# Respreading the expert tiles over all 32 steps of an iteration, with a lagged down projection, a mixture hand-off that crosses iterations, and double-buffered gate columns

A Trainium2 kernel in raw Bass, reviewed for correctness before it was run.

## The reference

~~~python
import numpy as np
import jax
import jax.numpy as jnp
def _softmax(x, axis=-1):
    return jax.nn.softmax(x, axis=axis)
def _gelu(x):
    return jax.nn.gelu(x, approximate=True)
def _silu(x):
    return jax.nn.silu(x)
def _sigmoid(x):
    return jax.nn.sigmoid(x)
def _layernorm(x, axis=-1, eps=1e-05):
    m = jnp.mean(x, axis=axis, keepdims=True)
    v = jnp.var(x, axis=axis, keepdims=True)
    return (x - m) / jnp.sqrt(v + eps)
def _scatter_add(tgt, idx, src, axis=0):
    return tgt.at[idx].add(src)
def _segment_sum(src, seg, n):
    return jax.ops.segment_sum(src, seg, n)
kernel_name = 'mk_prb_d1_jaxref_r8_69503d'
def setup_inputs(seed: int=0):
    np.random.seed(seed)
    _w = jnp.asarray
    def _L0_attn_setup():
        import jax, jax.numpy as jnp
        import numpy as np
        EPS = 1e-06
        N_HEADS = 16
        def _inner(x, y):
            return -x[..., 0] * y[..., 0] + jnp.sum(x[..., 1:] * y[..., 1:], axis=-1)
        def _project(x):
            sp = jnp.clip(x[..., 1:], -8.0, 8.0)
            x0 = jnp.sqrt(1.0 + jnp.sum(sp ** 2, axis=-1, keepdims=True) + EPS)
            return jnp.concatenate([x0, sp], axis=-1)
        def _exp_map(x, v):
            vx = _inner(v, x)[..., None]
            v_tan = v + vx * x
            v_ns = jnp.maximum(_inner(v_tan, v_tan), 0.0)
            v_n = jnp.minimum(jnp.sqrt(v_ns + EPS)[..., None], 5.0)
            res = jnp.cosh(v_n) * x + jnp.sinh(v_n) * v_tan / (v_n + EPS)
            return _project(res)
        def _log_map(x, y):
            y = _project(y)
            xy = jnp.minimum(_inner(x, y)[..., None], -(1.0 + EPS))
            d = jnp.maximum(jnp.arccosh(jnp.maximum(-xy, 1.0 + EPS)), 0.001)
            direc = y + xy * x
            dn = jnp.sqrt(jnp.maximum(_inner(direc, direc), EPS))[..., None]
            return d * direc / (dn + EPS)
        key = jax.random.key(seed)
        ks = jax.random.split(key, 5)
        B, T, d = (2, 128, 128)
        x = jax.random.normal(ks[0], (B, T, d), dtype=jnp.float32)
        s = 0.02
        Wq = jax.random.normal(ks[1], (d, d), dtype=jnp.float32) * s
        Wk = jax.random.normal(ks[2], (d, d), dtype=jnp.float32) * s
        Wv = jax.random.normal(ks[3], (d, d), dtype=jnp.float32) * s
        Wo = jax.random.normal(ks[4], (d, d), dtype=jnp.float32) * s
        return {'x': x, 'Wq': Wq, 'Wk': Wk, 'Wv': Wv, 'Wo': Wo}
    _L0_attn_in = _L0_attn_setup()
    def _L0_ffn_setup():
        import jax, jax.numpy as jnp
        import numpy as np
        TOP_K = 2
        key = jax.random.key(seed)
        k0, k1, k2, k3, k4 = jax.random.split(key, 5)
        B, S, H, I, E = (4, 256, 128, 352, 8)
        s_h = 1.0 / np.sqrt(H)
        s_i = 1.0 / np.sqrt(I)
        return {'x': jax.random.normal(k0, (B, S, H), jnp.float32), 'w_router': jax.random.normal(k1, (E, H), jnp.float32) * s_h, 'w_gate': jax.random.normal(k2, (E, I, H), jnp.float32) * s_h, 'w_up': jax.random.normal(k3, (E, I, H), jnp.float32) * s_h, 'w_down': jax.random.normal(k4, (E, H, I), jnp.float32) * s_i}
    _L0_ffn_in = _L0_ffn_setup()
    _d = {'L0_attn_x': _L0_attn_in['x'], 'L0_attn_Wq': _L0_attn_in['Wq'], 'L0_attn_Wk': _L0_attn_in['Wk'], 'L0_attn_Wv': _L0_attn_in['Wv'], 'L0_attn_Wo': _L0_attn_in['Wo'], 'L0_ffn_w_router': _L0_ffn_in['w_router'], 'L0_ffn_w_gate': _L0_ffn_in['w_gate'], 'L0_ffn_w_up': _L0_ffn_in['w_up'], 'L0_ffn_w_down': _L0_ffn_in['w_down']}
    _x0 = _d['L0_attn_x']
    _d['L0_attn_x'] = jax.random.normal(jax.random.fold_in(jax.random.key(seed), 1), (4, 1024, 128), dtype=_x0.dtype)
    del _x0
    return _d
def reference(L0_attn_x, L0_attn_Wq, L0_attn_Wk, L0_attn_Wv, L0_attn_Wo, L0_ffn_w_router, L0_ffn_w_gate, L0_ffn_w_up, L0_ffn_w_down):
    def _L0_attn_ref(x, Wq, Wk, Wv, Wo):
        import jax, jax.numpy as jnp
        import numpy as np
        EPS = 1e-06
        N_HEADS = 16
        def _inner(x, y):
            return -x[..., 0] * y[..., 0] + jnp.sum(x[..., 1:] * y[..., 1:], axis=-1)
        def _project(x):
            sp = jnp.clip(x[..., 1:], -8.0, 8.0)
            x0 = jnp.sqrt(1.0 + jnp.sum(sp ** 2, axis=-1, keepdims=True) + EPS)
            return jnp.concatenate([x0, sp], axis=-1)
        def _exp_map(x, v):
            vx = _inner(v, x)[..., None]
            v_tan = v + vx * x
            v_ns = jnp.maximum(_inner(v_tan, v_tan), 0.0)
            v_n = jnp.minimum(jnp.sqrt(v_ns + EPS)[..., None], 5.0)
            res = jnp.cosh(v_n) * x + jnp.sinh(v_n) * v_tan / (v_n + EPS)
            return _project(res)
        def _log_map(x, y):
            y = _project(y)
            xy = jnp.minimum(_inner(x, y)[..., None], -(1.0 + EPS))
            d = jnp.maximum(jnp.arccosh(jnp.maximum(-xy, 1.0 + EPS)), 0.001)
            direc = y + xy * x
            dn = jnp.sqrt(jnp.maximum(_inner(direc, direc), EPS))[..., None]
            return d * direc / (dn + EPS)
        B, T, d = x.shape
        h = N_HEADS
        dh = d // h
        mu = jnp.zeros((d,), dtype=x.dtype).at[0].set(1.0)
        v = _log_map(mu, x)
        def proj_h(w):
            hh = w.reshape(B, T, h, dh)
            sp = jnp.clip(hh[..., 1:], -5.0, 5.0)
            x0 = jnp.sqrt(1.0 + jnp.sum(sp ** 2, axis=-1, keepdims=True) + EPS)
            return jnp.transpose(jnp.concatenate([x0, sp], axis=-1), (0, 2, 1, 3))
        q = proj_h(v @ Wq.T)
        k = proj_h(v @ Wk.T)
        vv = jnp.transpose((v @ Wv.T).reshape(B, T, h, dh), (0, 2, 1, 3))
        sc = (-jnp.einsum('bhqi,bhki->bhqk', q[..., :1], k[..., :1]) + jnp.einsum('bhqc,bhkc->bhqk', q[..., 1:], k[..., 1:])) / dh ** 0.5
        at = jax.nn.softmax(sc, axis=-1)
        out = jnp.einsum('bhqk,bhkc->bhqc', at, vv)
        out = jnp.transpose(out, (0, 2, 1, 3)).reshape(B, T, d)
        return _project(_exp_map(mu, out @ Wo.T))
    def _L0_ffn_ref(x, w_router, w_gate, w_up, w_down):
        import jax, jax.numpy as jnp
        import numpy as np
        TOP_K = 2
        B, S, H = x.shape
        E = w_router.shape[0]
        xf = x.reshape(-1, H)
        logits = jnp.einsum('th,eh->te', xf, w_router)
        probs = jax.nn.softmax(logits, axis=-1)
        topw, topi = jax.lax.top_k(probs, TOP_K)
        topw = topw / jnp.sum(topw, axis=-1, keepdims=True)
        onehot = (topi[..., None] == jnp.arange(E)).astype(x.dtype)
        combine = jnp.einsum('tk,tke->te', topw, onehot)
        gate = jax.nn.silu(jnp.einsum('th,eih->eti', xf, w_gate))
        up = jnp.einsum('th,eih->eti', xf, w_up)
        down = jnp.einsum('eti,ehi->eth', gate * up, w_down)
        out = jnp.einsum('eth,te->th', down, combine)
        return out.reshape(B, S, H)
    x = L0_attn_x
    xn = _layernorm(x, axis=-1)
    x = x + _L0_attn_ref(xn, L0_attn_Wq, L0_attn_Wk, L0_attn_Wv, L0_attn_Wo) + _L0_ffn_ref(xn, L0_ffn_w_router, L0_ffn_w_gate, L0_ffn_w_up, L0_ffn_w_down)
    return x
_drawn_inputs = setup_inputs
def setup_inputs(seed=0):
    import zlib
    import numpy as np
    out = dict(_drawn_inputs(seed))
    spreads = {}
    factors = {'L0_attn_Wq': 25.891, 'L0_attn_Wk': 25.079, 'L0_attn_Wv': 8.0, 'L0_attn_Wo': 8.0}
    for name, (base, spread) in spreads.items():
        noise = np.random.default_rng([zlib.crc32(name.encode()), seed]).standard_normal(out[name].shape)
        drawn = base * np.exp(spread * noise) if base else spread * noise
        out[name] = jnp.asarray(drawn.astype(out[name].dtype))
    for name, factor in factors.items():
        out[name] = (out[name] * factor).astype(out[name].dtype)
    return out
~~~

## The kernel before

This version passed the check below.

Parts that the change does not touch are left out, as marked.

~~~python
from contextlib import ExitStack
import numpy as np
import concourse.bass as bass
from concourse import mybir
F32 = mybir.dt.float32
F32R = mybir.dt.float32r
F16 = mybir.dt.float16
I32 = mybir.dt.int32
ALU = mybir.AluOpType
ACT = mybir.ActivationFunctionType
AX = mybir.AxisListType
P = 128
def wait(eng, sem, value):
    if isinstance(value, int) and value <= 0:
        return
    eng.wait_ge(sem, value)
class Count:
    def __init__(self, eng, sem):
        self.eng, self.sem, self.base, self.n = eng, sem, 0, 0
    def then(self, ins):
        self.n += 1
        ins.then_inc(self.sem, 1)
        self.eng.wait_ge(self.sem, self.base + self.n)
def hyperbolic_attention_moe(nc, x, wq, wk, wv, wo, w_router, w_gate, w_up, w_down, out):
    B, T, D = x.shape
    E, I, _ = w_gate.shape
    H = 16
    DH = D // H
    SUB = T // P
    NT = B * SUB
    HG = 4
    NG = H // HG
    BLK = 512
    NB = B * T // BLK
    FT = E * I // P
    KT = T // P
    EPS = 1e-6
    LN_EPS = 1e-5
    QK_SCALE = 256.0
    SCORE_SCALE = float(DH) ** -0.5 / (QK_SCALE * QK_SCALE)
    SHIFT = 62.0
    assert D == P and DH == 8 and T == 1024 and E * I % P == 0 and NB == 8
    ROWS_E = P // E
    assert I == ROWS_E * FT
    queries_dram = nc.dram_tensor("queries_dram", [B, NG, P, T], F16).ap()
    keys_dram = nc.dram_tensor("keys_dram", [B, NG, P, T], F16).ap()
    combine_dram = nc.dram_tensor("combine_dram", [E, NT, P], F32).ap()
    x_in = x.rearrange("b (p a) d -> b p (a d)", p=P)
    out_view = out.rearrange("b (p a) d -> b p (a d)", p=P)
    def cols(start, n):
        return slice(start, start + n) if isinstance(start, int) else bass.ds(start, n)
    with ExitStack() as ctx:
        def sem(name):
            return ctx.enter_context(nc.semaphore(name))
        def sb(name, shape, dt, scope=ctx):
            return scope.enter_context(nc.sbuf_tensor(name, shape, dt))
# ... lines 57 to 66 left out
        bank = [ctx.enter_context(nc.psum_tensor(f"bank{i}", [P, 2 * BLK], F32)) for i in range(4)]
# ... lines 68 to 75 left out
        with ExitStack() as scope:
# ... lines 77 to 79 left out
            @block.sync
            def _(sp):
                for n, w in enumerate((wq, wk, wv, wo)):
                    sp.dma_start(raw_small[:, n * D:(n + 1) * D], w).then_inc(small_loaded, 16)
                sp.dma_start(raw_router[:, :], w_router).then_inc(small_loaded, 16)
                for b in range(B):
                    sp.dma_start(x_all[:, b * SUB * D:(b + 1) * SUB * D], x_in[b]).then_inc(x_loaded, 16)
                for w, k in ((w_gate, "gate"), (w_up, "up")):
                    sp.dma_start(raw[k][:, :], w.rearrange("e i h -> (e i) h").rearrange(
# ... lines 89 to 144 left out
        with ExitStack() as scope:
# ... lines 146 to 163 left out
            QKT_HALF = (5, 6, 7, 2)
            rt = sq[:, 0:6 * NT * E].rearrange("p (k n) -> p k n", k=6)
            @block.vector
            def _(dve):
# ... lines 168 to 196 left out
                with dve.Fori(0, B) as b:
# ... lines 198 to 215 left out
                    cols = bass.ds(b * T, T)
                    nc.vector.tensor_copy(xT_hi[:, cols], tokT[:, :]).then_inc(y_ready, 1)
                    dve.wait_ge(y_ready, 2 * (b + 1))
                    nc.vector.tensor_tensor(xT_lo[:, cols], tokT[:, :], xT_hi[:, cols].bitcast(F32),
# ... lines 220 to 269 left out
                NCH = 10
# ... lines 271 to 273 left out
                GH = SUB * H
# ... lines 275 to 309 left out
            def _(act):
                logs = Count(act, log_ready)
                def seed(kind, src, dst):
                    if kind == "sqrt":
                        logs.then(nc.scalar.activation(dst, src, ACT.Ln))
# ... lines 315 to 320 left out
                with act.Fori(0, B) as b:
                    act.wait_ge(tok_transposed, b + 1)
                    act.wait_ge(split_done, b + 1)
                    act.wait_ge(logits_done, b + 1)
                    nc.scalar.activation(tokT[:, :], bank[0][:, :], ACT.Copy).then_inc(tokT_ready, 1)
                    act.wait_ge(logits_done, b + 2)
                    nc.scalar.activation(logits[:, bass.ds(b * SUB, SUB), :],
# ... lines 328 to 336 left out
                nc.scalar.activation(combineT[:, :, :].rearrange("p h t -> p (h t)"), half(2)[:, 0:2 * P],
                                     ACT.Copy).then_inc(combineT_copied, 1)
                act.wait_ge(f_ready, 1)
                logs_before = logs.n
                def project(b):
                    act.wait_ge(tok_transposed, B + 1 + b)
                    act.wait_ge(split_done, B + 1)
                    act.wait_ge(logits_done, B + 1)
                    nc.scalar.activation(tokT[:, :], bank[0][:, :], ACT.Copy).then_inc(tokT_ready, 1)
                    act.wait_ge(raw_used, b + 1)
                    for a in range(SUB):
# ... lines 348 to 350 left out
                        nc.scalar.activation(qk_raw[:, :, a, :],
                                             src[:, 0:2 * D].rearrange("p (w d) -> p w d", w=2),
                                             ACT.Copy, scale=f_t).then_inc(qkv_copied, 1)
                        v_dst = v_all[:, cols(b * (NG * SUB * 32), NG * SUB * 32)].rearrange(
                            "p (g a c) -> p g a c", g=NG, a=SUB)[:, :, a, :]
                        nc.scalar.activation(v_dst, src[:, 2 * D:3 * D].rearrange("p (g c) -> p g c", g=NG),
                                             ACT.Copy, scale=f_t).then_inc(qkv_copied, 1)
                def time_seed(b):
                    act.wait_ge(seed_asked, 6 + 1 + b)
                    seed("sqrt", root[:, 1, :], root[:, 2, :])
                def copy_transposes(b):
                    act.wait_ge(qk_stored, 32 * (b + 1))
                    for n in range(0, 2 * NG, 2):
                        act.wait_ge(qkT_done, 2 * NG * b + n + 2)
                        nc.scalar.activation(qkT[:, n // NG, n % NG, :], half(QKT_HALF[n % 4]).bitcast(F16),
                                             ACT.Copy).then_inc(qkT_by_act, 1)
                project(0)
                with act.Fori(0, B - 1) as b:
# ... lines 369 to 385 left out
            def _(pe):
# ... lines 387 to 413 left out
                def project(b):
# ... lines 415 to 420 left out
                    for a in range(SUB):
                        pe.wait_ge(qkv_copied, 2 * (SUB * b + a) + 2)
                        nc.tensor.matmul(half(3 + a % 2)[:, 0:3 * D], tokT[:, a * P:(a + 1) * P],
                                         wqkvT[:, :], start=True, stop=True).then_inc(qkv_done, 1)
                def transpose_parts(b):
                    pe.wait_ge(parts_ready, b + 1)
# ... lines 427 to 441 left out
            @block.sync
            def _(sp):
                sp.wait_ge(combineT_copied, 1)
                for h in range(2):
                    sp.dma_start(combine_dram[:, h * (NT // 2):(h + 1) * (NT // 2), :].rearrange(
                        "e t p -> t e p"), combineT[:, h, :]).then_inc(combine_stored, 16)
                with sp.Fori(0, B) as b:
                    sp.wait_ge(qkT_by_act, NG * (b + 1) + 2)
                    sp.wait_ge(qkT_by_dve, NG * (b + 1) + 2)
                    for w, dram in enumerate((queries_dram, keys_dram)):
                        sp.dma_start(dram[bass.ds(b, 1)].rearrange("o g p t -> p (o g) t"),
                                     qkT[:, w, :, :]).then_inc(qk_stored, 16)
                sp.wait_ge(combine_stored, 32)
                sp.wait_ge(qk_stored, 32 * (B + 1))
        w_transposed = sem("w_transposed")
        w_hi_ready = sem("w_hi_ready")
# ... lines 458 to 461 left out
        with ExitStack() as scope:
            block = scope.enter_context(nc.Block())
            @block.tensor
            def _(pe):
                pe.wait_ge(experts_loaded, 48)
                for n, (kind, f0, m) in enumerate(groups):
                    wait(pe, w_evacuated, n - 7)
                    for j in range(m):
                        f = f0 + j
                        src = raw[kind][:, f::FT] if kind == "down" else raw[kind][:, f * P:(f + 1) * P]
                        mm = nc.tensor.transpose(half(n % 8)[:, j * P:(j + 1) * P], src, ident[:, :])
                    mm.then_inc(w_transposed, 1)
            @block.scalar
            def _(act):
                for n, (kind, f0, m) in enumerate(groups):
                    act.wait_ge(w_transposed, n + 1)
                    nc.scalar.activation(w_hi[kind][:, f0 * P:(f0 + m) * P], half(n % 8)[:, 0:m * P],
                                         ACT.Copy).then_inc(w_hi_ready, 1)
            @block.vector
            def _(dve):
                for n, (kind, f0, m) in enumerate(groups):
                    part = slice(f0 * P, (f0 + m) * P)
                    dve.wait_ge(w_hi_ready, n + 1)
                    nc.vector.tensor_tensor(w_lo[kind][:, part], half(n % 8)[:, 0:m * P],
                                            w_hi[kind][:, part].bitcast(F32), ALU.subtract
                                            ).then_inc(w_evacuated, 1)
        STEPS = 4 * KT
        UNITS = 4
        tile_at = {(f * 27) // FT: f for f in range(FT)}
        UNIT_T_AT = {2: 3, 10: 0, 18: 1, 26: 2}
        FINISH_T_AT, FINISH_O_AT, FFN_COPY_AT, FFN_T_AT = 4, 6, 28, 29
        FINISH_EXP_AT = 10
        FINISH_LINKS = 38
        def work_uses(kind):
            uses = []
            for s in range(STEPS):
                if s in UNIT_T_AT and (s != 2 or kind > 0):
                    uses.append(("unit", UNIT_T_AT[s]))
                if kind > 1 and s == FINISH_T_AT:
                    uses.append(("finishT", 0))
                if kind > 1 and s == FINISH_O_AT:
                    uses.append(("finishO", 0))
                if s == FFN_T_AT:
                    uses.append(("ffnT", 0))
                if s in tile_at:
                    uses.append(("tile", tile_at[s]))
            return uses
        USES = [work_uses(k) for k in range(3)]
        def work_base(i):
            if isinstance(i, int) and i < 2:
                return len(USES[0]) * i
            return len(USES[0]) + len(USES[1]) + (i - 2) * len(USES[2])
        def work_index(i, what, k=0):
            kind = min(i, 2) if isinstance(i, int) else 2
            return work_base(i) + USES[kind].index((what, k))
        slot_loaded = [sem(f"slot_loaded{g}") for g in range(2)]
        values_ready = [sem(f"values_ready{g}") for g in range(2)]
# ... lines 519 to 527 left out
        gate_done = sem("gate_done")
        work_free = sem("work_free")
        tanh_done = sem("tanh_done")
        combined = sem("combined")
        up_done = sem("up_done")
        up_free = sem("up_free")
        hidden_hi_ready = sem("hidden_hi_ready")
        h_ready = sem("h_ready")
        down_done = sem("down_done")
        ffn_copied = sem("ffn_copied")
        ffn_transposed = sem("ffn_transposed")
        finish_in = sem("finish_in")
        finish_transposed = sem("finish_transposed")
# ... lines 541 to 544 left out
        out_ready = sem("out_ready")
        out_stored = sem("out_stored")
        with ExitStack() as scope:
            q_slot = [sb(f"q_slot{g}", [P, T], F16, scope) for g in range(2)]
            k_slot = [sb(f"k_slot{g}", [P, T], F16, scope) for g in range(2)]
            v_slot = [sb(f"v_slot{g}", [P, KT, HG, 32], F32, scope) for g in range(2)]
            probs = [raw[k][:, 0:HG * BLK] for k in ("gate", "up")]
            tanh_g = [raw[k][:, HG * BLK:(HG + 1) * BLK] for k in ("gate", "up")]
            silu_g, silu_c, hidden, outT, ffn_out = (raw["down"][:, k * BLK:(k + 1) * BLK] for k in range(5))
            gate_cols = sb("gate_cols", [P, BLK], F32, scope)
            hidden_hi = [sb(f"hidden_hi{k}", [P, BLK], F32R, scope) for k in range(2)]
            hidden_lo = [sb(f"hidden_lo{k}", [P, BLK], F32R, scope) for k in range(2)]
            rden = sb("rden", [P, 4 * HG], F32, scope)
            fin_in = sb("fin_in", [P, 4, D], F32, scope)
            fin_T = sb("fin_T", [D, BLK], F32, scope)
            att = sb("att", [P, 4, D], F32, scope)
            fin_sq = sb("fin_sq", [P, 4, D - 1], F32, scope)
            shift = sb("shift", [P, 1], F32, scope)
            fs = sb("fs", [P, 8, 4], F32, scope)
            block = scope.enter_context(nc.Block())
            pv_ps, work_ps, up_ps, down_ps = half(4), half(5), half(6), half(7)
            queries_u = queries_dram.rearrange("b g p t -> (b g) p t")
            keys_u = keys_dram.rearrange("b g p t -> (b g) p t")
            @block.sync
            def _(sp):
                def load_gates(j):
                    for e in range(E):
                        src = combine_dram[e].rearrange("t p -> (t p)")[cols(j * BLK, BLK)]
                        sp.dma_start(gate_cols[e * ROWS_E:(e + 1) * ROWS_E, :],
                                     src.partition_broadcast(ROWS_E)).then_inc(gates_loaded, 16)
                def load_slot(j, g):
                    for dst, src in ((q_slot[g], queries_u), (k_slot[g], keys_u)):
                        sp.dma_start(dst[:, :], src[cols(2 * j + g, 1)].rearrange("o p t -> p (o t)")
                                     ).then_inc(slot_loaded[g], 16)
                def store(n):
                    sp.wait_ge(out_ready, n + 1)
                    sp.dma_start(out_view[cols(n // 2, 1), :, cols((n % 2) * BLK, BLK)].rearrange(
                        "o p c -> p (o c)"), att[:, :, :].rearrange("p a d -> p (a d)")
                                 ).then_inc(out_stored, 16)
                def iteration(i, loads, stores):
                    if loads:
                        sp.wait_ge(pv_done, STEPS * i + STEPS // 2)
                        load_slot(i + 1, 0)
                    if stores:
                        store(i - 2)
                    if loads:
                        sp.wait_ge(combined, FT * (i + 1))
                        load_gates(i + 1)
                        sp.wait_ge(pv_done, STEPS * i + STEPS)
                        load_slot(i + 1, 1)
                load_slot(0, 0)
                load_gates(0)
                load_slot(0, 1)
                iteration(0, True, False)
                iteration(1, True, False)
                with sp.Fori(2, NB - 1) as i:
                    iteration(i, True, True)
                iteration(NB - 1, False, True)
                store(NB - 2)
                store(NB - 1)
                sp.wait_ge(out_stored, 16 * (NB + 1))
            @block.gpsimd
            def _(pool):
                def fill_values(j, g):
                    src = v_all[:, cols((2 * j + g) * SUB * 32, SUB * 32)].rearrange(
                        "p (a h c) -> p (a h) c", a=SUB, c=DH)
                    nc.gpsimd.tensor_copy(v_slot[g][:, :, :, :].rearrange("p a h c -> p (a h) c")[:, :, 0:DH],
# ... lines 612 to 626 left out
                for g in range(2):
                    fill_values(0, g)
                def iteration(i, fills, finishes):
                    if finishes:
                        pool.wait_ge(work_free, work_index(i, "unit", 3) + 1)
                        gather_heads(i - 2)
                    if fills:
                        for g in range(2):
                            pool.wait_ge(pv_done, STEPS * i + STEPS // 2 * (g + 1))
                            fill_values(i + 1, g)
                iteration(0, True, False)
                iteration(1, True, False)
                with pool.Fori(2, NB - 1) as i:
                    iteration(i, True, True)
                iteration(NB - 1, False, True)
                pool.wait_ge(work_free, work_base(NB) + 1)
                gather_heads(NB - 2)
                gather_heads(NB - 1)
            @block.scalar
            def _(act):
                def iteration(i, finish):
                    for s in range(STEPS):
                        n = STEPS * i + s
                        for pr in range(2):
                            act.wait_ge(scores_done, 2 * n + pr + 1)
                            if pr == 0:
                                wait(act, pv_done, n - 1)
                            nc.scalar.activation(probs[s % 2][:, pr * 2 * BLK:(pr + 1) * 2 * BLK],
                                                 bank[pr][:, :], ACT.Exp, bias=shift[:, 0:1],
                                                 scale=SCORE_SCALE).then_inc(exp_done, 1)
                        if finish and s == FINISH_T_AT:
                            act.wait_ge(finish_transposed, i - 2 + 2)
                            nc.scalar.activation(fin_T[:, :], work_ps, ACT.Copy).then_inc(work_free, 1)
                        if finish and s == FINISH_EXP_AT:
                            exp_v(i - 2)
                        if s in tile_at:
                            f = tile_at[s]
                            act.wait_ge(gate_done, FT * i + f + 1)
                            wait(act, combined, FT * i + f - 1)
                            nc.scalar.activation(tanh_g[f % 2][:, :], work_ps, ACT.Tanh, scale=0.5
                                                 ).then_inc(tanh_done, 1)
                        if s == FFN_COPY_AT:
                            act.wait_ge(down_done, FT * (i + 1))
                            wait(act, ffn_transposed, i)
                            nc.scalar.activation(ffn_out[:, :], down_ps, ACT.Copy).then_inc(ffn_copied, 1)
                def exp_v(n):
                    act.wait_ge(finish_exp_asked, n + 1)
                    nc.scalar.activation(fs[:, 4, :], fs[:, 2, :], ACT.Exp).then_inc(finish_exp_ready, 1)
                act.wait_ge(shift_ready, 1)
                iteration(0, False)
                iteration(1, False)
                with act.Fori(2, NB) as i:
                    iteration(i, True)
                for n in (NB - 2, NB - 1):
                    act.wait_ge(finish_transposed, n + 2)
                    nc.scalar.activation(fin_T[:, :], work_ps, ACT.Copy).then_inc(work_free, 1)
                    exp_v(n)
            @block.vector
            def _(dve):
                chain = Count(dve, finish_chain)
                def expert_tile(i, f):
                    n = FT * i + f
                    dve.wait_ge(tanh_done, n + 1)
                    nc.vector.scalar_tensor_tensor(silu_g[:, :], tanh_g[f % 2][:, :], 1.0, work_ps,
                                                   ALU.add, ALU.mult).then_inc(work_free, 1)
                    dve.wait_ge(work_free, work_index(i, "tile", f) + 1)
                    if f == 0:
                        dve.wait_ge(gates_loaded, 16 * E * (i + 1))
                    nc.vector.tensor_tensor(silu_c[:, :], silu_g[:, :], gate_cols[:, :], ALU.mult
                                            ).then_inc(combined, 1)
                    dve.wait_ge(combined, n + 1)
                    dve.wait_ge(up_done, n + 1)
                    nc.vector.tensor_tensor(hidden[:, :], silu_c[:, :], up_ps, ALU.mult
                                            ).then_inc(up_free, 1)
                    dve.wait_ge(up_free, n + 1)
                    wait(dve, down_done, n - 1)
                    nc.vector.tensor_copy(hidden_hi[f % 2][:, :], hidden[:, :]).then_inc(hidden_hi_ready, 1)
                    dve.wait_ge(hidden_hi_ready, n + 1)
# ... lines 705 to 707 left out
                def copy_unit(i, q):
                    dve.wait_ge(pv_done, STEPS * i + KT * (q + 1))
                    wait(dve, unit_transposed, UNITS * i + q)
                    nc.vector.tensor_copy(outT[:, :], pv_ps).then_inc(unit_copied, 1)
                def divide_unit(i, q, use):
                    dve.wait_ge(unit_transposed, UNITS * i + q + 1)
                    heads = work_ps.rearrange("p (g c) -> p g c", c=32)
                    nc.vector.reciprocal(rden[:, :], heads[:, :, DH]).then_inc(den_ready, 1)
                    dve.wait_ge(den_ready, UNITS * i + q + 1)
                    at = (2 * i + q // 2) * SUB * 32 + (q % 2) * 4 * 32
                    dst = v_all[:, cols(at, 4 * 32)].rearrange("p (g c) -> p g c", c=DH)
                    nc.vector.tensor_tensor(dst, heads[:, :, 0:DH],
                                            rden[:, :].unsqueeze(2).to_broadcast([P, 4 * HG, DH]),
                                            ALU.mult).then_inc(work_free, 1)
                def root(dst, v, half_v, seed):
                    chain.then(nc.vector.tensor_scalar(half_v, v, 0.5, None, ALU.mult))
# ... lines 724 to 731 left out
                att_sp, wide = att[:, :, 1:D], [P, 4, D]
                def finish(n, k, use):
                    if k == 0:
                        dve.wait_ge(finish_o, n + 1)
                        dve.wait_ge(out_stored, 16 * (n + 1))
                        nc.vector.tensor_copy(att[:, :, :].rearrange("p a d -> p (a d)"), work_ps
                                              ).then_inc(work_free, 1)
                        dve.wait_ge(work_free, use + 1)
                    elif k == 1:
                        chain.then(nc.vector.tensor_tensor(fin_sq[:, :, :], att_sp, att_sp, ALU.mult))
# ... lines 742 to 752 left out
                    elif k == 5:
# ... lines 754 to 757 left out
                        chain.then(nc.vector.scalar_tensor_tensor(fs[:, 5, :], fs[:, 5, :], 0.5, fs[:, 3, :],
                                                                  ALU.mult, ALU.mult))
                    elif k == 6:
                        chain.then(nc.vector.tensor_tensor(
                            att[:, :, :], att[:, :, :], fs[:, 5, :].unsqueeze(2).to_broadcast(wide),
                            ALU.mult))
                    elif k == 7:
                        chain.then(nc.vector.tensor_scalar(att[:, :, :], att[:, :, :], 8.0, -8.0,
                                                           ALU.min, ALU.max))
                    elif k == 8:
                        chain.then(nc.vector.tensor_tensor(fin_sq[:, :, :], att_sp, att_sp, ALU.mult))
                    elif k == 9:
                        chain.then(nc.vector.tensor_reduce(fs[:, 0, :], fin_sq[:, :, :], AX.X, ALU.add))
                        chain.then(nc.vector.tensor_scalar(fs[:, 0, :], fs[:, 0, :], 1.0, EPS, ALU.add,
                                                           ALU.add))
                    elif k == 10:
                        root(fs[:, 1, :], fs[:, 0, :], fs[:, 6, :], fs[:, 7, :])
                        chain.then(nc.vector.tensor_copy(att[:, :, 0], fs[:, 1, :]))
                    elif k == 11:
                        nc.vector.tensor_tensor(att[:, :, :].rearrange("p a d -> p (a d)"),
                                                att[:, :, :].rearrange("p a d -> p (a d)"),
                                                x_all[:, cols(n * BLK, BLK)], ALU.add
                                                ).then_inc(out_ready, 1)
                def iteration(i, prev, fin):
                    for s in range(STEPS):
                        if s == 0 and prev:
                            copy_unit(i - 1, UNITS - 1)
                        if s in UNIT_T_AT and (s != 2 or prev):
                            q = UNIT_T_AT[s]
                            divide_unit(i - 1 if s == 2 else i, q, None)
                        if fin and FINISH_O_AT <= s < FINISH_O_AT + 12:
                            finish(i - 2, s - FINISH_O_AT,
                                   work_index(i, "finishO") if s == FINISH_O_AT else None)
                        if s == FFN_T_AT:
                            dve.wait_ge(ffn_transposed, i + 1)
                            x_blk = x_all[:, cols(i * BLK, BLK)]
                            nc.vector.tensor_tensor(x_blk, work_ps, x_blk, ALU.add).then_inc(work_free, 1)
                        if s in (8, 16, 24):
                            copy_unit(i, s // 8 - 1)
                        if s in tile_at:
                            expert_tile(i, tile_at[s])
                iteration(0, False, False)
                iteration(1, True, False)
                assert chain.n == 0
                with dve.Fori(2, NB) as i:
                    chain.base = (i - 2) * FINISH_LINKS
                    iteration(i, True, True)
                assert chain.n == FINISH_LINKS, chain.n
                chain.base = (NB - 3) * FINISH_LINKS
                copy_unit(NB - 1, UNITS - 1)
                divide_unit(NB - 1, UNITS - 1, None)
                for j, n in enumerate((NB - 2, NB - 1)):
                    for k in range(12):
                        finish(n, k, work_base(NB) + 2 + 2 * j)
            @block.tensor
            def _(pe):
                def scores(i, s):
                    g, qh, kt = s // 16, s // 8 % 2, s % 8
                    n = STEPS * i + s
                    if s % 16 == 0:
                        pe.wait_ge(slot_loaded[g], 32 * (i + 1))
                    for pr in range(2):
                        wait(pe, exp_done, 2 * n + pr - 1)
                        for j in range(2):
                            rows = slice(32 * (2 * pr + j), 32 * (2 * pr + j) + 32)
                            mm = nc.tensor.matmul(bank[pr][:, j * BLK:(j + 1) * BLK],
                                                  k_slot[g][rows, kt * P:(kt + 1) * P],
                                                  q_slot[g][rows, qh * BLK:(qh + 1) * BLK],
                                                  start=True, stop=True)
                        mm.then_inc(scores_done, 1)
                def weighted_values(i, s):
                    g, q, kt = s // 16, s // 8, s % 8
                    n = STEPS * i + s
                    pe.wait_ge(exp_done, 2 * n + 2)
                    if s % 16 == 0:
                        pe.wait_ge(values_ready[g], i + 1)
                        if isinstance(i, int) and i == 0:
                            pe.wait_ge(slots_zeroed, 4)
                    if kt == 0:
                        wait(pe, unit_copied, UNITS * i + q)
                    for h in range(HG):
                        mm = nc.tensor.matmul(pv_ps[32 * h:32 * h + 32, :], v_slot[g][:, kt, h, :],
                                              probs[s % 2][:, h * BLK:(h + 1) * BLK],
                                              start=(kt == 0), stop=(kt == KT - 1))
                    mm.then_inc(pv_done, 1)
                def split_product(dst, w, rows, hi, lo, first=True, last=True):
                    nc.tensor.matmul(dst, w_hi[w][:, rows], hi, start=first, stop=False)
                    nc.tensor.matmul(dst, w_hi[w][:, rows], lo, start=False, stop=False)
                    return nc.tensor.matmul(dst, w_lo[w][:, rows], hi, start=False, stop=last)
                def down(i, f):
                    pe.wait_ge(h_ready, FT * i + f + 1)
                    if f == 0:
                        wait(pe, ffn_copied, i)
                    split_product(down_ps, "down", slice(f * P, (f + 1) * P), hidden_hi[f % 2][:, :],
                                  hidden_lo[f % 2][:, :], f == 0, f == FT - 1).then_inc(down_done, 1)
                def expert_tile(i, f):
                    rows, c = slice(f * P, (f + 1) * P), cols(i * BLK, BLK)
                    wait(pe, work_free, work_index(i, "tile", f))
                    split_product(work_ps, "gate", rows, xT_hi[:, c], xT_lo[:, c]).then_inc(gate_done, 1)
                    wait(pe, up_free, FT * i + f)
                    split_product(up_ps, "up", rows, xT_hi[:, c], xT_lo[:, c]).then_inc(up_done, 1)
                    if f > 0:
                        down(i, f - 1)
                def four_transposes(src):
                    for a in range(4):
                        mm = nc.tensor.transpose(work_ps[:, a * P:(a + 1) * P], src[:, a * P:(a + 1) * P],
                                                 ident[:, :])
                    return mm
                def transpose_unit(i, q, use):
                    pe.wait_ge(unit_copied, UNITS * i + q + 1)
                    wait(pe, work_free, use)
                    four_transposes(outT).then_inc(unit_transposed, 1)
                def transpose_finish(n, use):
                    pe.wait_ge(finish_in, NG * (n + 1))
                    wait(pe, work_free, use)
                    four_transposes(fin_in[:, :, :].rearrange("p a d -> p (a d)")
                                    ).then_inc(finish_transposed, 1)
                def project_finish(n, use):
                    wait(pe, work_free, use)
                    for a in range(4):
                        mm = nc.tensor.matmul(work_ps[:, a * P:(a + 1) * P], fin_T[:, a * P:(a + 1) * P],
                                              woT[:, :], start=True, stop=True)
                    mm.then_inc(finish_o, 1)
                def iteration(i, prev, fin):
                    for s in range(STEPS):
                        scores(i, s)
                        if s in UNIT_T_AT and (s != 2 or prev):
                            q = UNIT_T_AT[s]
                            transpose_unit(i - 1 if s == 2 else i, q, work_index(i, "unit", q))
                        if fin and s == FINISH_T_AT:
                            transpose_finish(i - 2, work_index(i, "finishT"))
                        if fin and s == FINISH_O_AT:
                            project_finish(i - 2, work_index(i, "finishO"))
                        if s == FFN_T_AT:
                            pe.wait_ge(ffn_copied, i + 1)
                            wait(pe, work_free, work_index(i, "ffnT"))
                            four_transposes(ffn_out).then_inc(ffn_transposed, 1)
                        if s > 0:
                            weighted_values(i, s - 1)
                        if s in tile_at:
                            expert_tile(i, tile_at[s])
                        if s == FFN_COPY_AT - 1:
                            down(i, FT - 1)
                    weighted_values(i, STEPS - 1)
                iteration(0, False, False)
                iteration(1, True, False)
                with pe.Fori(2, NB) as i:
                    iteration(i, True, True)
                use = work_base(NB)
                transpose_unit(NB - 1, UNITS - 1, use)
                for j, n in enumerate((NB - 2, NB - 1)):
                    transpose_finish(n, use + 1 + 2 * j)
                    project_finish(n, use + 2 + 2 * j)
_INPUTS = ["L0_attn_x", "L0_attn_Wq", "L0_attn_Wk", "L0_attn_Wv", "L0_attn_Wo", "L0_ffn_w_router",
           "L0_ffn_w_gate", "L0_ffn_w_up", "L0_ffn_w_down"]
def kernel(**inputs):
    import concourse.bacc as bacc
    from concourse.bass_utils import run_bass_kernel_spmd
    nc = bacc.Bacc("TRN2", target_bir_lowering=False, num_devices=1)
    arrays, args = {}, []
    for name in _INPUTS:
        a = np.ascontiguousarray(inputs[name])
        arrays[f"in_{name}"] = a
        args.append(nc.dram_tensor(f"in_{name}", a.shape, mybir.dt.from_np(a.dtype),
                                   kind="ExternalInput").ap())
    shape = inputs["L0_attn_x"].shape
    out = nc.dram_tensor("out", shape, F32, kind="ExternalOutput").ap()
# ... lines 925 to 928 left out
~~~

## The change

The fused attention and MoE loop now spreads its 22 expert tiles evenly over all 32 attention steps. Previously they were packed into the first 26, with the mixture copied and transposed at the end. The down projection trails gate and up by two tiles (`DOWN_LAG`), so TensorE does not stall on the vector work of the tile just issued. The last two down products, the last weighted-values product and the mixture's copy, transpose and add move into the next iteration's first steps, with a matching epilogue. The gate columns get two halves so that the next block's gates can be fetched an iteration ahead.

~~~diff
--- before.py
+++ after.py
@@ -486,24 +486,25 @@
                                             w_hi[kind][:, part].bitcast(F32), ALU.subtract
                                             ).then_inc(w_evacuated, 1)
         STEPS = 4 * KT
         UNITS = 4
-        tile_at = {(f * 27) // FT: f for f in range(FT)}
+        tile_at = {(f * STEPS) // FT: f for f in range(FT)}
         UNIT_T_AT = {2: 3, 10: 0, 18: 1, 26: 2}
-        FINISH_T_AT, FINISH_O_AT, FFN_COPY_AT, FFN_T_AT = 4, 6, 28, 29
-        FINISH_EXP_AT = 10
+        FFN_COPY_AT, FFN_T_AT, FINISH_T_AT, FINISH_O_AT = 1, 3, 6, 9
+        FINISH_EXP_AT = 13
+        DOWN_LAG = 2
         FINISH_LINKS = 38
         def work_uses(kind):
             uses = []
             for s in range(STEPS):
                 if s in UNIT_T_AT and (s != 2 or kind > 0):
                     uses.append(("unit", UNIT_T_AT[s]))
+                if kind > 0 and s == FFN_T_AT:
+                    uses.append(("ffnT", 0))
                 if kind > 1 and s == FINISH_T_AT:
                     uses.append(("finishT", 0))
                 if kind > 1 and s == FINISH_O_AT:
                     uses.append(("finishO", 0))
-                if s == FFN_T_AT:
-                    uses.append(("ffnT", 0))
                 if s in tile_at:
                     uses.append(("tile", tile_at[s]))
             return uses
         USES = [work_uses(k) for k in range(3)]
@@ -550,9 +551,9 @@
             v_slot = [sb(f"v_slot{g}", [P, KT, HG, 32], F32, scope) for g in range(2)]
             probs = [raw[k][:, 0:HG * BLK] for k in ("gate", "up")]
             tanh_g = [raw[k][:, HG * BLK:(HG + 1) * BLK] for k in ("gate", "up")]
             silu_g, silu_c, hidden, outT, ffn_out = (raw["down"][:, k * BLK:(k + 1) * BLK] for k in range(5))
-            gate_cols = sb("gate_cols", [P, BLK], F32, scope)
+            gate_cols = sb("gate_cols", [P, 2 * BLK], F32, scope)
             hidden_hi = [sb(f"hidden_hi{k}", [P, BLK], F32R, scope) for k in range(2)]
             hidden_lo = [sb(f"hidden_lo{k}", [P, BLK], F32R, scope) for k in range(2)]
             rden = sb("rden", [P, 4 * HG], F32, scope)
             fin_in = sb("fin_in", [P, 4, D], F32, scope)
@@ -569,9 +570,9 @@
             def _(sp):
                 def load_gates(j):
                     for e in range(E):
                         src = combine_dram[e].rearrange("t p -> (t p)")[cols(j * BLK, BLK)]
-                        sp.dma_start(gate_cols[e * ROWS_E:(e + 1) * ROWS_E, :],
+                        sp.dma_start(gate_cols[e * ROWS_E:(e + 1) * ROWS_E, cols((j % 2) * BLK, BLK)],
                                      src.partition_broadcast(ROWS_E)).then_inc(gates_loaded, 16)
                 def load_slot(j, g):
                     for dst, src in ((q_slot[g], queries_u), (k_slot[g], keys_u)):
                         sp.dma_start(dst[:, :], src[cols(2 * j + g, 1)].rearrange("o p t -> p (o t)")
@@ -582,15 +583,15 @@
                         "o p c -> p (o c)"), att[:, :, :].rearrange("p a d -> p (a d)")
                                  ).then_inc(out_stored, 16)
                 def iteration(i, loads, stores):
                     if loads:
+                        wait(sp, combined, FT * i)
+                        load_gates(i + 1)
                         sp.wait_ge(pv_done, STEPS * i + STEPS // 2)
                         load_slot(i + 1, 0)
                     if stores:
                         store(i - 2)
                     if loads:
-                        sp.wait_ge(combined, FT * (i + 1))
-                        load_gates(i + 1)
                         sp.wait_ge(pv_done, STEPS * i + STEPS)
                         load_slot(i + 1, 1)
                 load_slot(0, 0)
                 load_gates(0)
@@ -643,9 +644,13 @@
                 gather_heads(NB - 2)
                 gather_heads(NB - 1)
             @block.scalar
             def _(act):
-                def iteration(i, finish):
+                def copy_mixture(i):
+                    act.wait_ge(down_done, FT * (i + 1))
+                    wait(act, ffn_transposed, i)
+                    nc.scalar.activation(ffn_out[:, :], down_ps, ACT.Copy).then_inc(ffn_copied, 1)
+                def iteration(i, prev, finish):
                     for s in range(STEPS):
                         n = STEPS * i + s
                         for pr in range(2):
                             act.wait_ge(scores_done, 2 * n + pr + 1)
@@ -653,8 +658,10 @@
                                 wait(act, pv_done, n - 1)
                             nc.scalar.activation(probs[s % 2][:, pr * 2 * BLK:(pr + 1) * 2 * BLK],
                                                  bank[pr][:, :], ACT.Exp, bias=shift[:, 0:1],
                                                  scale=SCORE_SCALE).then_inc(exp_done, 1)
+                        if prev and s == FFN_COPY_AT:
+                            copy_mixture(i - 1)
                         if finish and s == FINISH_T_AT:
                             act.wait_ge(finish_transposed, i - 2 + 2)
                             nc.scalar.activation(fin_T[:, :], work_ps, ACT.Copy).then_inc(work_free, 1)
                         if finish and s == FINISH_EXP_AT:
@@ -664,20 +671,17 @@
                             act.wait_ge(gate_done, FT * i + f + 1)
                             wait(act, combined, FT * i + f - 1)
                             nc.scalar.activation(tanh_g[f % 2][:, :], work_ps, ACT.Tanh, scale=0.5
                                                  ).then_inc(tanh_done, 1)
-                        if s == FFN_COPY_AT:
-                            act.wait_ge(down_done, FT * (i + 1))
-                            wait(act, ffn_transposed, i)
-                            nc.scalar.activation(ffn_out[:, :], down_ps, ACT.Copy).then_inc(ffn_copied, 1)
                 def exp_v(n):
                     act.wait_ge(finish_exp_asked, n + 1)
                     nc.scalar.activation(fs[:, 4, :], fs[:, 2, :], ACT.Exp).then_inc(finish_exp_ready, 1)
                 act.wait_ge(shift_ready, 1)
-                iteration(0, False)
-                iteration(1, False)
+                iteration(0, False, False)
+                iteration(1, True, False)
                 with act.Fori(2, NB) as i:
-                    iteration(i, True)
+                    iteration(i, True, True)
+                copy_mixture(NB - 1)
                 for n in (NB - 2, NB - 1):
                     act.wait_ge(finish_transposed, n + 2)
                     nc.scalar.activation(fin_T[:, :], work_ps, ACT.Copy).then_inc(work_free, 1)
                     exp_v(n)
@@ -691,9 +695,10 @@
                                                    ALU.add, ALU.mult).then_inc(work_free, 1)
                     dve.wait_ge(work_free, work_index(i, "tile", f) + 1)
                     if f == 0:
                         dve.wait_ge(gates_loaded, 16 * E * (i + 1))
-                    nc.vector.tensor_tensor(silu_c[:, :], silu_g[:, :], gate_cols[:, :], ALU.mult
+                    nc.vector.tensor_tensor(silu_c[:, :], silu_g[:, :],
+                                            gate_cols[:, cols((i % 2) * BLK, BLK)], ALU.mult
                                             ).then_inc(combined, 1)
                     dve.wait_ge(combined, n + 1)
                     dve.wait_ge(up_done, n + 1)
                     nc.vector.tensor_tensor(hidden[:, :], silu_c[:, :], up_ps, ALU.mult
@@ -777,22 +782,24 @@
                         nc.vector.tensor_tensor(att[:, :, :].rearrange("p a d -> p (a d)"),
                                                 att[:, :, :].rearrange("p a d -> p (a d)"),
                                                 x_all[:, cols(n * BLK, BLK)], ALU.add
                                                 ).then_inc(out_ready, 1)
+                def add_mixture(i):
+                    dve.wait_ge(ffn_transposed, i + 1)
+                    x_blk = x_all[:, cols(i * BLK, BLK)]
+                    nc.vector.tensor_tensor(x_blk, work_ps, x_blk, ALU.add).then_inc(work_free, 1)
                 def iteration(i, prev, fin):
                     for s in range(STEPS):
                         if s == 0 and prev:
                             copy_unit(i - 1, UNITS - 1)
                         if s in UNIT_T_AT and (s != 2 or prev):
                             q = UNIT_T_AT[s]
                             divide_unit(i - 1 if s == 2 else i, q, None)
+                        if prev and s == FFN_T_AT:
+                            add_mixture(i - 1)
                         if fin and FINISH_O_AT <= s < FINISH_O_AT + 12:
                             finish(i - 2, s - FINISH_O_AT,
                                    work_index(i, "finishO") if s == FINISH_O_AT else None)
-                        if s == FFN_T_AT:
-                            dve.wait_ge(ffn_transposed, i + 1)
-                            x_blk = x_all[:, cols(i * BLK, BLK)]
-                            nc.vector.tensor_tensor(x_blk, work_ps, x_blk, ALU.add).then_inc(work_free, 1)
                         if s in (8, 16, 24):
                             copy_unit(i, s // 8 - 1)
                         if s in tile_at:
                             expert_tile(i, tile_at[s])
@@ -805,11 +812,12 @@
                 assert chain.n == FINISH_LINKS, chain.n
                 chain.base = (NB - 3) * FINISH_LINKS
                 copy_unit(NB - 1, UNITS - 1)
                 divide_unit(NB - 1, UNITS - 1, None)
+                add_mixture(NB - 1)
                 for j, n in enumerate((NB - 2, NB - 1)):
                     for k in range(12):
-                        finish(n, k, work_base(NB) + 2 + 2 * j)
+                        finish(n, k, work_base(NB) + 3 + 2 * j)
             @block.tensor
             def _(pe):
                 def scores(i, s):
                     g, qh, kt = s // 16, s // 8 % 2, s % 8
@@ -851,14 +859,16 @@
                     split_product(down_ps, "down", slice(f * P, (f + 1) * P), hidden_hi[f % 2][:, :],
                                   hidden_lo[f % 2][:, :], f == 0, f == FT - 1).then_inc(down_done, 1)
                 def expert_tile(i, f):
                     rows, c = slice(f * P, (f + 1) * P), cols(i * BLK, BLK)
+                    if f >= DOWN_LAG:
+                        down(i, f - DOWN_LAG)
+                    elif not isinstance(i, int) or i > 0:
+                        down(i - 1, f - DOWN_LAG + FT)
                     wait(pe, work_free, work_index(i, "tile", f))
                     split_product(work_ps, "gate", rows, xT_hi[:, c], xT_lo[:, c]).then_inc(gate_done, 1)
                     wait(pe, up_free, FT * i + f)
                     split_product(up_ps, "up", rows, xT_hi[:, c], xT_lo[:, c]).then_inc(up_done, 1)
-                    if f > 0:
-                        down(i, f - 1)
                 def four_transposes(src):
                     for a in range(4):
                         mm = nc.tensor.transpose(work_ps[:, a * P:(a + 1) * P], src[:, a * P:(a + 1) * P],
                                                  ident[:, :])
@@ -866,8 +876,12 @@
                 def transpose_unit(i, q, use):
                     pe.wait_ge(unit_copied, UNITS * i + q + 1)
                     wait(pe, work_free, use)
                     four_transposes(outT).then_inc(unit_transposed, 1)
+                def transpose_mixture(i, use):
+                    pe.wait_ge(ffn_copied, i + 1)
+                    wait(pe, work_free, use)
+                    four_transposes(ffn_out).then_inc(ffn_transposed, 1)
                 def transpose_finish(n, use):
                     pe.wait_ge(finish_in, NG * (n + 1))
                     wait(pe, work_free, use)
                     four_transposes(fin_in[:, :, :].rearrange("p a d -> p (a d)")
@@ -883,32 +897,33 @@
                         scores(i, s)
                         if s in UNIT_T_AT and (s != 2 or prev):
                             q = UNIT_T_AT[s]
                             transpose_unit(i - 1 if s == 2 else i, q, work_index(i, "unit", q))
+                        if prev and s == FFN_T_AT:
+                            transpose_mixture(i - 1, work_index(i, "ffnT"))
                         if fin and s == FINISH_T_AT:
                             transpose_finish(i - 2, work_index(i, "finishT"))
                         if fin and s == FINISH_O_AT:
                             project_finish(i - 2, work_index(i, "finishO"))
-                        if s == FFN_T_AT:
-                            pe.wait_ge(ffn_copied, i + 1)
-                            wait(pe, work_free, work_index(i, "ffnT"))
-                            four_transposes(ffn_out).then_inc(ffn_transposed, 1)
                         if s > 0:
                             weighted_values(i, s - 1)
+                        elif prev:
+                            weighted_values(i - 1, STEPS - 1)
                         if s in tile_at:
                             expert_tile(i, tile_at[s])
-                        if s == FFN_COPY_AT - 1:
-                            down(i, FT - 1)
-                    weighted_values(i, STEPS - 1)
                 iteration(0, False, False)
                 iteration(1, True, False)
                 with pe.Fori(2, NB) as i:
                     iteration(i, True, True)
                 use = work_base(NB)
+                weighted_values(NB - 1, STEPS - 1)
+                for f in range(FT - DOWN_LAG, FT):
+                    down(NB - 1, f)
                 transpose_unit(NB - 1, UNITS - 1, use)
+                transpose_mixture(NB - 1, use + 1)
                 for j, n in enumerate((NB - 2, NB - 1)):
-                    transpose_finish(n, use + 1 + 2 * j)
-                    project_finish(n, use + 2 + 2 * j)
+                    transpose_finish(n, use + 2 + 2 * j)
+                    project_finish(n, use + 3 + 2 * j)
 _INPUTS = ["L0_attn_x", "L0_attn_Wq", "L0_attn_Wk", "L0_attn_Wv", "L0_attn_Wo", "L0_ffn_w_router",
            "L0_ffn_w_gate", "L0_ffn_w_up", "L0_ffn_w_down"]
 def kernel(**inputs):
     import concourse.bacc as bacc
~~~

## The check

The check is the build for the chip, then a run in the instruction-level simulator with its race detector on. The run must end, and the outputs must be finite and agree with the reference within bounds. The ways it can end:

A. it passes
B. a data race: two accesses to the same memory (SBUF, PSUM or DRAM) that nothing orders, a PSUM bank conflict among them
C. a semaphore race: a wait that different increments can meet, or an increment or clear that is not ordered with a wait and can change what the wait sees
D. deadlock or hang: instructions wait on each other for ever, whether the build finds the cycle, the simulator stops, or the run times out
E. NaN or inf turns up in an output or on the way
F. wrong values: finite, but they differ from the reference by more than the check allows
G. a read of memory that was never written or still holds another tile's data, or an access out of bounds
H. the build refuses the kernel: no space, an operand or instruction that the hardware rules do not allow, or a check of the builder such as low-precision accumulation
I. the chip stops the program with an error

## The review, before the run

Constants: FT = 22, STEPS = 32, NB = 8, E = 8. `tile_at` is now steps 0, 1, 2, 4, 5, 7, 8, 10, 11, 13, 14, 16, 17, 18, 20, 21, 23, 24, 26, 27, 29, 30.

**`work_ps` / `work_free`.** The use lists have 25, 27 and 29 entries. Within a step the order is unit, ffnT, finishT, finishO, tile, and PE and DVE follow it. Step 2 runs unit 3 then tile 2; steps 3, 6 and 9 hold no tile. In the epilogue, unit, mixture, finishT, finishO, finishT, finishO take base+0 to base+5. This matches `use + 2 + 2 * j`, `use + 3 + 2 * j` and DVE's `work_base(NB) + 3 + 2 * j`. Safe.

**Down lag.** Tile n runs down n-2 before its gate product. `wait(dve, down_done, n - 1)` protects `hidden_hi[f % 2]`, and 22 is even, so parity holds across iterations. Downs (i-1, 20) and (i-1, 21) run at steps 0 and 1, and the epilogue runs the last two. Safe.

**`down_ps`, `ffn_out`.** `copy_mixture(i-1)` waits for `down_done` = 22i, which PE reaches in step 1. `down(i, 0)` runs at step 2 and waits for `ffn_copied` >= i. `ffn_transposed` guards reuse of `ffn_out`. Safe.

**Moved weighted values.** PE does scores(i, 0), then weighted_values(i-1, 31). `copy_unit(i-1, 3)`, `load_slot(i, 1)` and `fill_values(i, 1)` wait for `pv_done` = 32i. None is needed before that point, so there is no cycle.

**Finish.** `FINISH_EXP_AT - FINISH_O_AT` is still 4. Step 13 now also holds tile 9. ACT waits for the exp request before tanh 9, and DVE reaches k = 4 before that tile. The request line is not shown, but the visible k = 5 code suggests that it consumes the exponential there. Small deadlock risk.

**`x_all`.** `add_mixture(i-2)` runs one iteration before `finish(i-2, 11)`, with `work_free` waits between. Safe.

**SBUF.** 2 KiB more per partition. The tensors that can be counted come to about 200 KiB of roughly 208, so it probably fits. The `% 2` offset expression already appears in `store`.

**`gate_cols` bytes.** `load_gates(i + 1)` refills the half last read in iteration i-1, after `wait(sp, combined, FT * i)`. The overwrite is ordered.

**`gates_loaded`: least trust.** Each load is 8 DMAs of +16, so 128, all on one semaphore. DVE waits `gates_loaded, 16 * E * (i + 1)`.

Before, `load_gates(i + 1)` came after `combined` = 22(i+1). DVE reaches that count only after passing its wait for load i, so one load was outstanding at a time.

Now SP issues `load_gates(0)`, `load_slot(0, 1)`, and then `iteration(0, ...)`. There `wait(sp, combined, 0)` returns without emitting a wait, so `load_gates(1)` follows at once. Sixteen DMAs worth 256 are in flight while DVE waits for 128, and increments of load 1 can stand in for missing ones of load 0.

`combined` = 22i proves only that load i-1 was awaited. DVE's next wait is 128(i+1).

The Trainium skill's DMA page (Bandwidth & Descriptors) says that completion is not FIFO per issuing engine. It also says that two in-flight DMAs sharing a semaphore can satisfy a wait before the earlier one has landed, and it asks for one semaphore per in-flight slot. `slot_loaded` already has one per slot; the doubled `gate_cols` does not.

In simulated time load 0 probably lands early and the values come out right. The race detector should still object to the ambiguous wait. It could instead name the DMA write against the `silu_c` read.

**Numerics.** The arithmetic and accumulation order are unchanged.

Chances: A 0.17, B 0.11, C 0.61, D 0.04, E 0.01, F 0.02, G 0.01, H 0.03, I 0.00.

Forecast: C.

## The result

The version failed with a semaphore race.

~~~text
SemaphoreRace: DVE (I-2809) waits for semaphore $138 gates_loaded >= 128, which can be met by SP (I-1479) (incremented it to 16), SP (I-1480) (incremented it to 32), SP (I-1481) (incremented it to 48), SP (I-1482) (incremented it to 64), SP (I-1483) (incremented it to 80), SP (I-1484) (incremented it to 96), SP (I-1485) (incremented it to 112), SP (I-1486) (incremented it to 128) and also by SP (I-1489) (incremented it to 144), SP (I-1490) (incremented it to 160), SP (I-1491) (incremented it to 176), SP (I-1492) (incremented it to 192), SP (I-1493) (incremented it to 208), SP (I-1494) (incremented it to 224), SP (I-1495) (incremented it to 240), SP (I-1496) (incremented it to 256): on hardware the wait may pass after either.
~~~

## The repair

A later version passed the same check. Against the failing version:

~~~diff
--- before.py
+++ after.py
@@ -579,18 +579,19 @@
                                      ).then_inc(slot_loaded[g], 16)
                 def store(n):
                     sp.wait_ge(out_ready, n + 1)
                     sp.dma_start(out_view[cols(n // 2, 1), :, cols((n % 2) * BLK, BLK)].rearrange(
                         "o p c -> p (o c)"), att[:, :, :].rearrange("p a d -> p (a d)")
                                  ).then_inc(out_stored, 16)
                 def iteration(i, loads, stores):
                     if loads:
                         wait(sp, combined, FT * i)
+                        sp.wait_ge(gates_loaded, 16 * E * (i + 1))
                         load_gates(i + 1)
                         sp.wait_ge(pv_done, STEPS * i + STEPS // 2)
                         load_slot(i + 1, 0)
                     if stores:
                         store(i - 2)
                     if loads:
                         sp.wait_ge(pv_done, STEPS * i + STEPS)
                         load_slot(i + 1, 1)
                 load_slot(0, 0)
~~~

## Why

**The lines.** `load_gates(j)` issues E = 8 DMAs, each with `.then_inc(gates_loaded, 16)`, so one load adds 128. DVE waits once per block, at f == 0, with `dve.wait_ge(gates_loaded, 16 * E * (i + 1))`. That wait means "load i has landed" only if no increment of load i+1 can arrive while load i is open.

**Before the change.** SP ran `sp.wait_ge(combined, FT * (i + 1))` ahead of `load_gates(i + 1)`. DVE reaches that count only by doing tile 0 of block i, which lies behind its wait for load i. So at most one load was outstanding.

**After the change.** SP runs `wait(sp, combined, FT * i)` ahead of `load_gates(i + 1)`. This protects the bytes: the half being refilled was last read in block i-1. It says nothing about load i.

On trip 0 the value is 0, and the helper returns on `value <= 0` without emitting a wait. SP's order is then `load_slot(0, 0)`, `load_gates(0)`, `load_slot(0, 1)`, and `load_gates(1)` with no wait between the loads.

The message fits this count. I-1479 to I-1486 are eight increments, to 16 through 128. I-1489 to I-1496 are eight more, to 144 through 256. The gap of two numbers matches the two DMAs of `load_slot(0, 1)`. The DVE wait for 128 can be met by either group, and the tool refuses it.

On later trips too, the `combined` wait says nothing about load i. `combined` = 22i proves only that DVE passed its wait for 128i, which is load i-1. SP's `pv_done` wait for 32i comes behind PE's wait for `load_slot(i, 0)`, which SP issued after `load_gates(i)`. The message names only the wait for 128, so what the tool would say of later trips is not shown.

**The repair.** Its only change is `sp.wait_ge(gates_loaded, 16 * E * (i + 1))` between the `combined` wait and `load_gates(i + 1)`.

- On trip 0 SP waits for 128, which only load 0 can supply, and then issues load 1.
- On trip i it waits for 128(i+1), which is all of loads 0 to i.

By induction one load is outstanding at a time, so every value of DVE's wait is reached only when load i is complete. SP may then be ahead of DVE, so the semaphore may already stand above 128(i+1) when DVE arrives. That does no harm, because load i has landed.

This cures the fault and does not merely silence the check: it restores the order that the old `combined` wait had supplied indirectly. The added wait cannot deadlock, since it is for DMAs that SP has already issued. Both halves of `gate_cols` and the early prefetch remain; its cost in time is not shown.

The repair touches none of the rest of the change. The step table, `DOWN_LAG`, `copy_mixture`, `add_mixture`, the moved `weighted_values` and the epilogue numbering all pass the check as written.

One semaphore per half of `gate_cols` would also separate the loads (not run). Load j+2 waits for `combined` = 22(j+1), and DVE has passed its wait for load j by then.

**Not settled.** The evidence does not show what values the failing version would have produced. The counts in the message rise through load 0 first, so the simulated values may well have been right.

## On a chip

Yes, it could do harm: increments of load 1 could bring `gates_loaded` to 128 while part of load 0 is still in flight, and DVE would multiply by gate columns that have not arrived, giving wrong values. This rests on the Trainium skill's page "DMA: Bandwidth & Descriptors", which reports stale partitions observed on trn2 when two DMAs in flight shared one semaphore; this kernel was not shown on a chip.

## The review in hindsight

The forecast and the cause were both right. The deciding step was to treat the bytes and the semaphore of `gate_cols` separately. Having found the overwrite ordered by `wait(sp, combined, FT * i)`, the review went on to ask what that wait proves about load i, and put numbers on it: "Sixteen DMAs worth 256 are in flight while DVE waits for 128". The tool listed exactly those sixteen increments.

Noticing that `wait(sp, combined, 0)` emits nothing was what placed the first failure on trip 0. Comparing with the old wait, `combined` = 22(i+1), showed which order had been lost.

The review pointed to one semaphore per slot as the remedy. The repair kept the single semaphore and added a wait on SP, so a separate semaphore was not the only cure.

## What to carry to other kernels

When a buffer is doubled so that its load can be issued earlier, check the semaphore as well as the bytes: a wait that frees the buffer half need not show that the previous load has landed. Count how many loads can be in flight on one semaphore, and where a wait is meant for the earlier load alone, require that the previous load is complete before the next is issued, or give each slot its own semaphore and count the loads in flight on each again. Work out the first trip by hand, since a helper that drops waits for zero or less can leave two loads issued with nothing between them.
